# Expert-routed gated block followed by a BitNet feed-forward with Hadamard transform

A Trainium2 kernel in raw Bass, and a series of changes to it. Each change is traced through the code, then its result is given.

The kernel sorts 2048 tokens by expert, gathers their rows into `xs`, and applies a normalised, gated expert product to 19 work items. It then runs a feed-forward over 16 tiles of 128 rows, with quantised activations, gate, up and down products, and a Hadamard mixing step. Each engine has its own instruction stream: TensorE multiplies and transposes into eight PSUM banks, the scalar and vector engines normalise, round and multiply, and SP issues loads and the transposing DMAs `turn_x` and `turn_y`. Tiles pass through the feed-forward as a software pipeline, with most buffers holding two slots chosen by `t % 2`. All order between engines comes from counting semaphores, and the vector engine orders its own dependent steps with `Steps` on `dve_step`.

## The inputs

The reference program's inputs, by name, type and shape:

~~~text
x: float32 [4, 512, 512]
itok_BxS_13_99985: int32 [4, 512]
ctx_2048: float32 [4, 512, 512]
g_xattn: float32 [1]
g_ffn: float32 [1]
L0_ffn_w_gate: float32 [2048, 512]
L0_ffn_w_up: float32 [2048, 512]
L0_ffn_w_down: float32 [512, 2048]
~~~

## The kernel

This version passes the check below. Parts that the changes do not touch are left out, as marked.

~~~python
from contextlib import ExitStack
import concourse.bass as bass
from concourse import mybir
F32 = mybir.dt.float32
F32R = mybir.dt.float32r
BF16 = mybir.dt.bfloat16
I32 = mybir.dt.int32
I8 = mybir.dt.int8
ALU = mybir.AluOpType
ACT = mybir.ActivationFunctionType
AX_X = mybir.AxisListType.X
P = 128
T = 2048
D = 512
F = 2048
E = 4
NT = T // P
DC = D // P
FC = F // P
NQ = F // 512
VOCAB = 25000
PER_EXPERT = VOCAB // E
NI = NT + E - 1
N_LEAD = 6
LN_EPS = 1e-5
Q_EPS = 1e-5
QB = 128.0
MAGIC = 12582912.0
HAD_SCALE = float(F) ** -0.5
C_TRI, C_SUM, C_RANK = 0, P // 2, P
C_IOTA, C_ID, C_H, C_ONE = P, 2 * P, 3 * P, 4 * P
C_TOK, C_ROW = 5 * P, 5 * P + NT
C_PART, C_N = 5 * P + 2 * NT, 5 * P + 2 * NT + 4
FIRST = 2
def ds(i, n=1):
    return bass.ds(i, n)
class Steps:
    def __init__(self, eng, sem, base=0):
        self.eng, self.sem, self.base, self.n = eng, sem, base, 0
    def did(self, ins):
        ins.then_inc(self.sem, 1)
        self.n += 1
        return self.n
    def wait(self, number=None):
        self.eng.wait_ge(self.sem, self.base + (self.n if number is None else number))
def gated_moe_bitnet_kernel(nc, x, ids, ctxt, wgate, wup, wdown, gates, consts, out):
    with ExitStack() as persistent:
        def sb(name, shape, dt, stack=persistent):
            return stack.enter_context(nc.sbuf_tensor(name, shape, dt))
        def sem(name):
            return persistent.enter_context(nc.semaphore(name))
        cst = sb("cst", [P, C_N], F32)
        ident = cst[:, C_ID:C_ID + P]
        had = cst[:, C_H:C_H + P]
        tri_bf = cst[:, C_TRI:C_TRI + P // 2].bitcast(BF16)
        one_bf = cst[:, C_SUM:C_SUM + P // 2].bitcast(BF16)
        xs = sb("xs", [P, NT, D], F32)
        wq = sb("wq", [P, 3, DC * F], BF16)
# ... lines 59 to 87 left out
        early = ExitStack()
        stage = sb("stage", [P, 4, 4 * D], F32, early)
        ct_hi = sb("ct_hi", [P, E * DC, D], F32R, early)
        ct_lo = sb("ct_lo", [P, E * DC, D], F32R, early)
# ... lines 92 to 109 left out
        lo_f = sb("lo_f", [P, NT], F32, early)
        iota_bf = sb("iota_bf", [P, P], BF16, early)
        pick_part = sb("pick_part", [P, NT, 2, NT], BF16, early)
        order_part = sb("order_part", [P, 2, NT], F32, early)
        start = sb("start", [P, E + 1], F32, early)
        start_i = sb("start_i", [P, E], I32, early)
        cut_i = sb("cut_i", [P, E], I32, early)
        cut = sb("cut", [P, E], F32, early)
        cut_row = sb("cut_row", [P, E], F32, early)
        cut_place = sb("cut_place", [P, E], F32, early)
        tile_e = sb("tile_e", [P, NT], F32, early)
        place_e = sb("place_e", [P, NT], F32, early)
        base_mask = sb("base_mask", [P, NT], F32, early)
        cut_mask = sb("cut_mask", [P, 3, 4], F32, early)
        weight = sb("weight", [P, NI], F32, early)
        tile_tab = sb("tile_tab", [P, NI], I32, early)
        exp_tab = sb("exp_tab", [P, NI], I32, early)
        xT_whole = [wq[:, 0, 2 * D * k:2 * D * (k + 1)].bitcast(F32) for k in range(FIRST)]
        def w8(w, c):
            if w == 2 and c == 3:
                return stage[:, 2, F // 2:F // 2 + F // 4].bitcast(I8)
            slot = c + 1 if w == 2 else c
            return wq[:, min(w + 1, 2), slot * F:slot * F + F // 2].bitcast(I8)
        early.close()
        late = ExitStack()
        xqT = sb("xqT", [P, 2, DC, P], BF16, late)
        sg = sb("sg", [P, 2, 512], F32, late)
        prod = sb("prod", [P, 2, FC, P], F32, late)
        bfly = sb("bfly", [P, FC, P], F32, late)
        mixed = sb("mixed", [P, 2, 3, FC // 2, P], F32, late)
        mT = sb("mT", [P, 2, 4, P], F32, late)
        ident_bf = sb("ident_bf", [P, P], BF16, late)
        yT_end = sb("yT_end", [P, NQ, 4, P], BF16, late)
        y = sb("y", [P, 2, F], F32, late)
        yq = sb("yq", [P, 2, F], BF16, late)
        y8 = sb("y8", [P, 2, 512], I8, late)
        yqT = sb("yqT", [P, NQ, 4, P], BF16, late)
        ymax_part = sb("ymax_part", [P, 2, 4], F32, late)
        ymax = sb("ymax", [P, 2], F32, late)
        yamax = sb("yamax", [P, 2], F32, late)
        yrec = sb("yrec", [P, 2], F32, late)
        yqs = sb("yqs", [P, 2], F32, late)
        out_s = sb("out_s", [P, NT], F32, late)
        res = sb("res", [P, 2, D], F32, late)
        late.close()
        bank = [persistent.enter_context(nc.psum_tensor(f"bank{b}", [P, 512], F32)) for b in range(8)]
        ps_xT, ps_h, ps_aT, ps_y, ps_rank, ps_order, ps_wsum = (bank[b] for b in (0, 1, 2, 3, 4, 5, 6))
        ps_y_last = bank[4]
        ps_gate, ps_up, ps_mT, ps_had, ps_down = bank[0], (bank[1], bank[2]), (bank[3], bank[5]), bank[4], (bank[6], bank[7])
        end_had = (ps_had, ps_up[0])
        first_h, first_xT = (ps_h, bank[4]), (ps_xT, bank[5])
        first_gate, first_up = (bank[7], bank[4]), (bank[5], bank[6])
        ps_down_last, ps_yT = bank[0], (bank[2], bank[5], bank[3], bank[4])
        in_ids, in_small, in_gate = sem("in_ids"), sem("in_small"), sem("in_gate")
        iota_set = sem("iota_set")
        in_rank, rank_bank_set = sem("in_rank"), sem("rank_bank_set")
        in_slot = [sem(f"in_slot{c}") for c in range(4)]
        gathered = [sem(f"gathered{t}") for t in range(7)]
        dve_step, pool_step, act_step = sem("dve_step"), sem("pool_step"), sem("act_step")
        member_set, rank_done, picks_set, order_done, order_set = map(
            sem, ("member_set", "rank_done", "picks_set", "order_done", "order_set"))
        tables_set, tanh_done = sem("tables_set"), sem("tanh_done")
        ct_hi_set, ct_lo_set = sem("ct_hi_set"), sem("ct_lo_set")
        stats_set, rstd_set, xn_set = sem("stats_set"), sem("rstd_set"), sem("xn_set")
        xT_done, xT_hi_set, xT_lo_set = sem("xT_done"), sem("xT_hi_set"), sem("xT_lo_set")
        h_done, sil_set, act_set = sem("h_done"), sem("sil_set"), sem("act_set")
        aT_done, aT_hi_set, aT_lo_set = sem("aT_done"), sem("aT_hi_set"), sem("aT_lo_set")
        y_done, item_done = sem("y_done"), sem("item_done")
        wabs_set, wsum_done = sem("wabs_set"), sem("wsum_done")
        wscale_set, wround_set, wq_set = sem("wscale_set"), sem("wround_set"), sem("wq_set")
# ... lines 180 to 198 left out
        W_DRAM = (wgate, wup, wdown)
        @block.sync
        def _(sp):
            sp.dma_start(idt[:, :], ids).then_inc(in_ids, 16)
            sp.dma_start(cst[:, 0:C_RANK], consts[:, 0:C_RANK]).then_inc(in_rank, 16)
            sp.dma_start(cst[:, C_RANK:C_N], consts[:, C_RANK:C_N]).then_inc(in_small, 16)
            sp.dma_start(gate_in[:, :], gates).then_inc(in_gate, 16)
            for e in range(E):
                if e == E - 1:
                    sp.wait_ge(gathered[1], 16)
                sp.dma_start(stage[:, e, :], ctxt[:, e, :]).then_inc(in_slot[e], 16)
            for w in range(3):
                for c in range(4):
                    if w == 0:
                        sp.wait_ge(ct_lo_set, c + 1)
                        sp.wait_ge(h_done, FIRST)
                    else:
                        sp.wait_ge(wround_set, 4 * (w - 1) + c + 1)
                    sp.dma_start(stage[:, c, :], W_DRAM[w][:, c, :]).then_inc(in_slot[c], 16)
            sp.wait_ge(wround_set, 9)
            def turn_x(t):
                sp.wait_ge(xq_set, t + 1)
                if t >= 1:
                    sp.wait_ge(gate_done, NQ * (t - 1) + 1)
                if t >= 2:
                    sp.wait_ge(up_done, NQ * (t - 1))
                sp.dma_start_transpose(xqT[:, t % 2, :, :], xq[:, t % 2, :]).then_inc(xqT_set, 16)
            def turn_y(t, m):
                if t == NT - 2:
                    sp.wait_ge((yq_end_set, yq_end_act)[m // 2], m % 2 + 1)
                else:
                    sp.wait_ge(yq_set, t * NQ + (m + 1))
                if t >= 1:
                    sp.wait_ge(down_done, (t - 1) * NQ + (m + 1))
                sp.dma_start_transpose(yqT[:, m, :, :], yq[:, t % 2, 512 * m:512 * (m + 1)]).then_inc(yqT_set[m], 16)
            turn_x(0)
            for t in range(NT + 1):
                if t >= 4:
                    turn_y(t - 4, 3)
                if t >= 3:
                    turn_y(t - 3, 0)
                    turn_y(t - 3, 1)
                if t + 1 < NT:
                    turn_x(t + 1)
                if t >= 3:
                    turn_y(t - 3, 2)
            turn_y(NT - 3, 3)
            for m in range(NQ):
                turn_y(NT - 2, m)
# ... lines 248 to 350 left out
        def _(pe):
# ... lines 352 to 371 left out
            spin_x = cst[:, C_IOTA:C_IOTA + 2 * P].bitcast(BF16)
            pe.wait_ge(in_small, 16)
            def spin(count):
                for _ in range(count):
                    nc.tensor.matmul(bank[7][:, :], spin_w, spin_x, start=True, stop=True)
            def expert_of(k):
                return pe.value_load(exp_tab[0:1, ds(k)], min_val=0, max_val=E - 1)
            def product(bank_, lhs_hi, lhs_lo, e, done):
# ... lines 380 to 385 left out
                last.then_inc(done, 1)
            def first_product(k, between=None):
                e = expert_of(k)
                pe.wait_ge(ct_hi_set, e + 1)
                pe.wait_ge(xT_hi_set, k + 1)
                for c in range(DC):
                    if c == DC // 2 and between is not None:
                        between()
                    last = nc.tensor.matmul(first_h[k][:, :], xT_whole[k][:, c * P:(c + 1) * P],
                                            stage[:, ds(e), c * D:(c + 1) * D], start=(c == 0), stop=(c == DC - 1))
                last.then_inc(h_done, 1)
            def x_transposes(k, b):
                pe.wait_ge(xn_set, k + 1)
                f32_transposes(first_xT[k] if k < FIRST else ps_xT, lambda c: xn[:, b, c * P:(c + 1) * P], xT_done)
            def up_product(k, b):
                e = expert_of(k)
# ... lines 402 to 405 left out
                product(ps_h, xT_hi[:, :], xT_lo[:, :], e, h_done)
            def a_transposes(k):
                pe.wait_ge(act_set, k + 1)
                f32_transposes(ps_aT, lambda c: act[:, c * P:(c + 1) * P], aT_done)
            def down_product(k, bank_=ps_y):
                e = expert_of(k)
                if k < FIRST:
                    pe.wait_ge(ct_lo_set, e + 1)
                pe.wait_ge(aT_hi_set, k + 1)
                pe.wait_ge(aT_lo_set, k + 1)
                product(bank_, aT_hi[:, :], aT_lo[:, :], e, y_done)
            spin(18)
            pe.wait_ge(stats_set, 1)
            spin(5)
            x_transposes(0, 0)
            spin(4)
            pe.wait_ge(tables_set, 1)
            first_product(0, lambda: x_transposes(1, 1))
            first_product(1, lambda: a_transposes(0))
            x_transposes(2, 0)
            down_product(0)
            a_transposes(1)
            def first_gate_up(n):
                if n == 0:
                    pe.wait_ge(xqT_set, 16)
                    pe.wait_ge(wq_set, 8)
                if n >= 2:
                    pe.wait_ge(sg_set, n - 1)
                for c in range(DC):
                    last = nc.tensor.matmul(first_gate[n % 2][:, :], xqT[:, 0, c, :],
                                            wq[:, 0, c * F + 512 * n:c * F + 512 * (n + 1)],
                                            start=(c == 0), stop=(c == DC - 1))
                last.then_inc(gate_done, 1)
# ... lines 439 to 445 left out
            for k in range(2, NI):
                up_product(k, k % 2)
                if k + 1 < NI:
                    x_transposes(k + 1, 1 - k % 2)
                if k == NI - 3:
                    first_gate_up(1)
# ... lines 452 to 459 left out
                if k % 5 == 3 and k // 5 < 3:
                    pe.wait_ge(wabs_set, k // 5 * 4 + 4)
                    nc.tensor.matmul(ps_wsum[:, 0:4], cst[:, C_ONE:C_ONE + P],
                                     wabs[:, :], start=True, stop=True).then_inc(wsum_done, 1)
            def gate_up(t, b, n):
# ... lines 465 to 499 left out
            def body(t, b, gu=True, had_=True, down=True, down_last=True):
                for n in range(NQ):
                    y_quarter, t_down, b_down = (down, t - 3, 1 - b) if n == 3 else (down_last, t - 4, b)
                    m = (n - 3) % NQ
                    opening = isinstance(t, int) and t == 2 and n == 0
                    if had_ and not opening:
                        mix_transposes(t - 2, b, n)
                    if gu:
                        if isinstance(t, int) and t == 1 and n == 1:
                            down_product(NI - 1)
                        gate_up(t, b, n)
                    if opening:
                        mix_transposes(t - 2, b, n)
                    if had_:
                        q = (t - 2) * NQ + n
                        if not (isinstance(q, int) and q == 0):
                            pe.wait_ge(y_set, q)
                        hadamard(t - 2, n, ps_had)
                    if y_quarter:
                        if m == 0 and not (isinstance(t, int) and t < 5):
                            pe.wait_ge(res_set, t - 4)
                        down_product_int(t_down, b_down, m)
# ... lines 522 to 526 left out
            def drain():
                Z, A, B, C = NT - 4, NT - 3, NT - 2, NT - 1
# ... lines 529 to 582 left out
                                            start=True, stop=True)
                last.then_inc(yT_done, 1)
            for t in range(1, 4):
                if t == 3:
                    pe.wait_ge(wq_set, 12)
                body(t, t % 2, had_=t >= 2, down=t >= 3, down_last=False)
            with pe.Fori(2, NT // 2 - 1) as pair:
                for b in range(2):
                    t = pair * 2
                    body(t + b, b)
            for t in range(NT - 2, NT):
                body(t, t % 2)
            drain()
        @block.scalar
        def _(act_e):
            act_e.wait_ge(in_small, 16)
            nc.scalar.activation(iota_bf[:, :], cst[:, C_IOTA:C_IOTA + P], ACT.Copy).then_inc(iota_set, 1)
            act_e.wait_ge(in_gate, 16)
            nc.scalar.activation(tanh_g[:, :], gate_in[:, :], ACT.Tanh).then_inc(tanh_done, 1)
            nc.scalar.activation(item_var[:, :], gate_in[:, :], ACT.Silu).then_inc(act_step, 1)
            act_e.wait_ge(pick_tile_set, 1)
            act_e.wait_ge(in_small, 16)
            nc.scalar.activation(pick_part[:, :, 1, :], pick_tile[:, :, :], ACT.Copy,
                                 scale=cst[:, C_PART:C_PART + 1]).then_inc(row_picks_set, 1)
            def ct_upper(e):
                act_e.wait_ge(in_slot[e], 16)
                nc.scalar.activation(ct_hi[:, e * DC:(e + 1) * DC, :].rearrange("p c n -> p (c n)"), stage[:, e, :],
                                     ACT.Copy).then_inc(ct_hi_set, 1)
            def x_upper(k, b):
                act_e.wait_ge(xT_done, k + 1)
                nc.scalar.activation(xT_whole[k] if k < FIRST else xT_hi[:, :],
                                     (first_xT[k] if k < FIRST else ps_xT)[:, :], ACT.Copy).then_inc(xT_hi_set, 1)
            def silu_h(k):
                act_e.wait_ge(h_done, k + 1)
                nc.scalar.activation(sil, (first_h[k] if k < FIRST else ps_h)[:, :], ACT.Silu).then_inc(sil_set, 1)
            def a_upper(k):
                act_e.wait_ge(aT_done, k + 1)
                nc.scalar.activation(aT_hi[:, :], ps_aT[:, :], ACT.Copy).then_inc(aT_hi_set, 1)
            def weight_abs(w, c):
                act_e.wait_ge(in_slot[c], w * 16 + 32)
                if w == 2:
                    act_e.wait_ge(wq_set, 4 + c + 1)
                nc.scalar.activation(wq[:, 2, c * F:(c + 1) * F], stage[:, c, :], ACT.Abs,
                                     accum_out=wabs[:, c:c + 1]).then_inc(wabs_set, 1)
            def weight_round(w, c):
                act_e.wait_ge(wscale_set, w + 1)
                if w == 2 and c == 3:
                    act_e.wait_ge(wround_set, 11)
                nc.scalar.activation(w8(w, c), stage[:, c, :], ACT.Copy,
                                     scale=wscale[:, w:w + 1]).then_inc(wround_set, 1)
            for e in range(E - 1):
# ... lines 634 to 639 left out
            def ln_normalise(t, b):
                act_e.wait_ge(frstd_set, t + 1)
                nc.scalar.activation(xn2[:, b, :], xs[:, ds(t), :].rearrange("p a n -> p (a n)"), ACT.Identity,
                                     scale=ffn_rstd[:, b:b + 1], bias=ffn_shift[:, b:b + 1]).then_inc(xn2_set, 1)
            def ln_round(t, b):
                act_e.wait_ge(xqs_set, t + 1)
                nc.scalar.activation(xn2[:, b, :], xn2[:, b, :], ACT.Copy, bias=MAGIC,
                                     scale=xqs[:, b:b + 1]).then_inc(xround_set, 1)
# ... lines 648 to 694 left out
            def y_widen(t, b, m):
                act_e.wait_ge(yround_set, t * NQ + m + 1)
                nc.scalar.activation(yq[:, b, 512 * m:512 * (m + 1)], y8[:, m % 2, :], ACT.Copy).then_inc(yq_set, 1)
            def mT_evacuate(t, n):
                q = t * NQ + n
                act_e.wait_ge(mT_done, q + 1)
                if not (isinstance(q, int) and q < 2):
                    act_e.wait_ge(had_done, q - 1)
                nc.scalar.activation(mT[:, n % 2, :, :].rearrange("p c m -> p (c m)"), ps_mT[n % 2][:, :],
                                     ACT.Copy).then_inc(mT_set, 1)
            def y_evacuate(t, b, n, bank_):
                act_e.wait_ge(had_done, t * NQ + n + 1)
                nc.scalar.activation(y[:, b, 512 * n:512 * (n + 1)], bank_[:, :], ACT.Copy).then_inc(y_set, 1)
            def body(t, b, gu=True, had_=True, rnd=True, rnd_last=True, xt=True):
                for n in range(NQ):
                    rounding, t_rnd, b_rnd = (rnd, t - 3, 1 - b) if n >= 1 else (rnd_last, t - 4, b)
                    m = (n - 1) % NQ
                    if had_:
                        mT_evacuate(t - 2, n)
                    if rounding and n != 1:
                        y_round(t_rnd, b_rnd, m)
                    if gu:
                        q = t * NQ + n
                        act_e.wait_ge(gate_done, q + 1)
                        if not (isinstance(q, int) and q < 2):
                            act_e.wait_ge(prod_set, q - 1)
                        if n == 0:
                            act_e.wait_ge(factors_set, t + 1)
                        nc.scalar.activation(sg[:, n % 2, :], ps_gate[:, :], ACT.Silu,
                                             scale=gate_s[:, b:b + 1]).then_inc(sg_set, 1)
                    if rounding and n == 1:
                        act_e.wait_ge(yqs_set, t_rnd + 1)
                        y_round(t_rnd, b_rnd, m)
                    if rounding:
                        y_widen(t_rnd, b_rnd, m)
                    if isinstance(t, int) and t == 1:
                        if n == 0:
                            ln_round(2, 0)
                            ln_normalise(3, 1)
                    elif isinstance(t, int) and t == 2:
                        if n == 0:
                            ln_round(3, 1)
                    elif xt and n == 0:
                        ln_normalise(t + 1, 1 - b)
                    elif xt and n == 2:
                        ln_round(t + 1, 1 - b)
                    if had_:
                        y_evacuate(t - 2, b, n, ps_had)
            def end_integers(t, m, i):
                b = t % 2
                if i % 2 == 0:
                    act_e.wait_ge(yqs_set, t + 1)
                if i < 2:
                    act_e.wait_ge(yq_set, (NT - 2) * NQ)
                else:
                    act_e.wait_ge(yq_end_act, i - 1)
                nc.scalar.activation(y8[:, i % 2, :], y[:, b, 512 * m:512 * (m + 1)], ACT.Copy,
                                     scale=yqs[:, b:b + 1]).then_inc(yround_set, 1)
                act_e.wait_ge(yround_set, (NT - 2) * NQ + i + 1)
                act_e.wait_ge(yqT_set[m], t * 16 - 16)
                nc.scalar.activation(yq[:, b, 512 * m:512 * (m + 1)], y8[:, i % 2, :],
                                     ACT.Copy).then_inc(yq_end_act, 1)
            def drain():
                Z, A, B, C = NT - 4, NT - 3, NT - 2, NT - 1
                def integers(t, m):
                    y_round(t, t % 2, m)
                    y_widen(t, t % 2, m)
                mT_evacuate(B, 0)
                mT_evacuate(B, 1)
                integers(Z, 3)
                y_evacuate(B, B % 2, 0, end_had[0])
                y_evacuate(B, B % 2, 1, end_had[1])
                act_e.wait_ge(yqs_set, A + 1)
                integers(A, 0)
                mT_evacuate(B, 2)
                mT_evacuate(B, 3)
                integers(A, 1)
                y_evacuate(B, B % 2, 2, end_had[0])
                y_evacuate(B, B % 2, 3, end_had[1])
                integers(A, 2)
                mT_evacuate(C, 0)
                mT_evacuate(C, 1)
                integers(A, 3)
                y_evacuate(C, C % 2, 0, end_had[0])
                mT_evacuate(C, 2)
                y_evacuate(C, C % 2, 1, end_had[1])
                mT_evacuate(C, 3)
                end_integers(B, 2, 0)
                y_evacuate(C, C % 2, 2, end_had[0])
                end_integers(B, 3, 1)
                y_evacuate(C, C % 2, 3, end_had[1])
                end_integers(C, 1, 2)
                end_integers(C, 3, 3)
                for m in (1, 3):
                    act_e.wait_ge(yT_done, m + 1)
                    nc.scalar.activation(yT_end[:, m, :, :].rearrange("p g t -> p (g t)"), ps_yT[m][:, :],
                                         ACT.Copy).then_inc(yT_act_set, 1)
            for t in range(1, 4):
                body(t, t % 2, had_=t >= 2, rnd=t >= 3, rnd_last=False, xt=t >= 3)
# ... lines 794 to 797 left out
            for t in range(NT - 2, NT):
                body(t, t % 2, xt=t < NT - 1)
                if t == NT - 2:
                    nc.scalar.activation(ident_bf[:, :], ident, ACT.Copy).then_inc(ident_set, 1)
            drain()
        @block.vector
        def _(dve):
            tt, ts, stt = nc.vector.tensor_tensor, nc.vector.tensor_scalar, nc.vector.scalar_tensor_tensor
            st = Steps(dve, dve_step)
            dve.wait_ge(in_ids, 16)
            for e in range(1, E):
                st.did(ts(member[:, e, :], idt[:, :], float(PER_EXPERT * e), None, ALU.is_ge))
            st.did(nc.vector.memset(incl[:, :], 1.0))
            nc.vector.memset(ps_order[:, 63:64], 0.0).then_inc(rank_bank_set, 1)
            st.wait()
            st.did(ts(member[:, 0, :], member[:, 1, :], -1.0, 1.0, ALU.mult, ALU.add))
            for e in range(1, E - 1):
                last = tt(member[:, e, :], member[:, e, :], member[:, e + 1, :], ALU.subtract)
            last.then_inc(member_set, 1)
            def ct_lower(e):
                dve.wait_ge(ct_hi_set, e + 1)
                hi = ct_hi[:, e * DC:(e + 1) * DC, :].rearrange("p c n -> p (c n)")
                lo = ct_lo[:, e * DC:(e + 1) * DC, :].rearrange("p c n -> p (c n)")
                tt(lo, stage[:, e, :], hi.bitcast(F32), ALU.subtract).then_inc(ct_lo_set, 1)
            dve.wait_ge(rank_done, 1)
            st.did(nc.vector.tensor_tensor_scan(excl[:, :], incl[:, :], ps_order[:, 63:127], 0.0, ALU.mult, ALU.add))
            st.wait()
            pl = place[:, :, :].rearrange("p e t -> p (e t)")
            st.did(tt(pl, ps_rank[:, 0:64], excl[:, :], ALU.add))
            st.wait()
            st.did(tt(pl, pl, member[:, :, :].rearrange("p e t -> p (e t)"), ALU.mult))
            st.wait()
            with nc.allow_low_precision(reason="whole numbers below T"):
                st.did(nc.vector.tensor_reduce(pos_i[:, :], place[:, :, :].rearrange("p e t -> p t e"), AX_X, ALU.add))
            st.wait()
            hi_step = st.did(ts(hi_i[:, :], pos_i[:, :], 7, None, ALU.logical_shift_right))
            lo_step = st.did(ts(lo_i[:, :], pos_i[:, :], P - 1, None, ALU.bitwise_and))
            st.wait(hi_step)
            dve.wait_ge(in_small, 16)
            tt(pick_tile[:, :, :], cst[:, C_IOTA:C_IOTA + NT].unsqueeze(1).to_broadcast([P, NT, NT]),
               hi_i[:, :].unsqueeze(2).to_broadcast([P, NT, NT]), ALU.is_equal).then_inc(pick_tile_set, 1)
            st.wait(lo_step)
            st.did(nc.vector.tensor_copy(lo_f[:, :], lo_i[:, :]))
            st.wait()
            dve.wait_ge(iota_set, 1)
            def row_picks(half):
                for t in range(NT // 2 * half, NT // 2 * (half + 1)):
                    last = ts(pick_row[:, t, :], iota_bf[:, :], lo_f[:, t:t + 1], None, ALU.is_equal)
                last.then_inc(picks_set, 1)
            row_picks(0)
            dve.wait_ge(pick_tile_set, 1)
            tt(pick_part[:, :, 0, :], pick_tile[:, :, :],
               cst[:, C_IOTA:C_IOTA + NT].unsqueeze(2).to_broadcast([P, NT, NT]), ALU.mult).then_inc(picks_set, 1)
            row_picks(1)
            dve.wait_ge(order_done, 1)
            st.did(nc.vector.tensor_copy(order_part[:, :, :].rearrange("p a t -> p (a t)"), ps_wsum[:, 0:2 * NT]))
            st.wait()
            stt(order[:, :], order_part[:, 0, :], float(P), order_part[:, 1, :], ALU.mult,
                ALU.add).then_inc(order_set, 1)
            row0 = cst[:, C_ROW:C_ROW + NT]
            places = cst[:, C_TOK:C_TOK + NT]
            part = cst[:, C_PART:C_PART + 1]
            firsts = excl[:, :].rearrange("p (e t) -> p e t", e=E)[:, :, 0]
            st.did(nc.vector.tensor_copy(start[:, 0:E], firsts))
            st.did(nc.vector.memset(start[:, E:E + 1], float(T)))
            st.did(nc.vector.tensor_copy(start_i[:, :], firsts))
            st.wait()
            st.did(ts(cut_i[:, :], start_i[:, :], 7, None, ALU.logical_shift_right))
# ... lines 866 to 889 left out
            L, X = N_LEAD, N_LEAD + E - 1
# ... lines 891 to 898 left out
            st.did(copy(tile_tab[:, L:X], cut[:, 1:E]))
            copy(tile_tab[:, X:NI], cst[:, C_IOTA + L:C_IOTA + NT]).then_inc(tables_set, 1)
            dve.wait_ge(tables_set, 1)
            def tile_of(k):
# ... lines 903 to 905 left out
            def rows(tau):
                return xs[:, ds(tau), :].rearrange("p a n -> p (a n)")
            def stats(k, b, s, tau=None):
# ... lines 909 to 911 left out
                nc.vector.memset(spacer[:, :], 0.0)
                nc.vector.bn_aggr(item_mv[:, b, :], item_stats[:, b, :]).then_inc(stats_set, 1)
            def normalise(k, b, tau=None):
                tau = tile_of(k) if tau is None else tau
# ... lines 916 to 919 left out
            def x_lower(k, b):
                dve.wait_ge(xT_hi_set, k + 1)
                tt(xT_lo[:, :], ps_xT[:, :], xT_hi[:, :].bitcast(F32), ALU.subtract).then_inc(xT_lo_set, 1)
            def act_mul(k):
                dve.wait_ge(sil_set, k + 1)
                tt(act, (first_h[k] if k < FIRST else ps_h)[:, :], sil, ALU.mult).then_inc(act_set, 1)
# ... lines 926 to 954 left out
            def ln_stats(t, b, s):
                s.did(nc.vector.bn_stats(ffn_stats[:, b, :], rows(t)))
            def ln_aggregate(t, b, s):
                s.wait()
                nc.vector.memset(spacer[:, :], 0.0)
                nc.vector.bn_aggr(ffn_mv[:, b, :], ffn_stats[:, b, :]).then_inc(fstats_set, 1)
            def ln_max(t, b, s):
                dve.wait_ge(xn2_set, t + 1)
# ... lines 963 to 967 left out
            def ln_reciprocal(t, b):
                dve.wait_ge(xamax_set, t + 1)
                nc.vector.reciprocal(xrec[:, b:b + 1], xamax[:, b:b + 1]).then_inc(xrec_set, 1)
            def ln_quantise(t, b):
                dve.wait_ge(xround_set, t + 1)
                if not (isinstance(t, int) and t < 2):
                    dve.wait_ge(xqT_set, t * 16 - 16)
                ts(xq[:, b, :], xn2[:, b, :], MAGIC, QB - 1, ALU.subtract, ALU.min).then_inc(xq_set, 1)
            def weight_scale(w):
# ... lines 977 to 981 left out
                st.wait()
                nc.vector.reciprocal(wscale[:, own], wmean[:, own]).then_inc(wscale_set, 1)
            def weight_clip(w, c):
                j = 4 * w + c
# ... lines 986 to 989 left out
            def ln_scale_first(t, b):
                step = ln_max(t, b, st)
                ln_clip(b, st, step)
                ln_reciprocal(t, b)
                dve.wait_ge(xrec_set, t + 1)
                ts(xqs[:, b:b + 1], xrec[:, b:b + 1], QB, 1.0, ALU.mult, ALU.mult).then_inc(xqs_set, 1)
            def multiply(t, b, n):
                dve.wait_ge(sg_set, t * NQ + (n + 1))
                dve.wait_ge(up_done, t * NQ + (n + 1))
                up = first_up if isinstance(t, int) and t == 0 else ps_up
                tt(prod[:, b, 4 * n:4 * n + 4, :].rearrange("p c m -> p (c m)"), up[n % 2][:, :],
                   sg[:, n % 2, :], ALU.mult).then_inc(prod_set, 1)
# ... lines 1002 to 1007 left out
            def levels(n, part):
                st.did(butterfly_part(0, n, 0, part))
                return st.did(butterfly_part(0, n, 1, part))
# ... lines 1011 to 1087 left out
            def y_max(t, b, part, quarters, s):
                first, end = quarters
                dve.wait_ge(y_set, t * NQ + end)
                return s.did(nc.vector.tensor_reduce(ymax_part[:, b, part:part + 1], y[:, b, 512 * first:512 * end],
                                                     AX_X, ALU.max, apply_absolute_value=True))
            def y_max_all(b, s, part_step, parts=2):
                s.wait(part_step)
                return s.did(nc.vector.tensor_reduce(ymax[:, b:b + 1], ymax_part[:, b, 0:parts], AX_X, ALU.max))
            def y_clip(t, b, s, max_step):
                dve.wait_ge(factors_set, t + 1)
                s.wait(max_step)
                ts(yamax[:, b:b + 1], ymax[:, b:b + 1], up_s[:, ds(t)], Q_EPS, ALU.mult, ALU.max).then_inc(yamax_set, 1)
            def y_reciprocal(t, b):
                dve.wait_ge(yamax_set, t + 1)
                nc.vector.reciprocal(yrec[:, b:b + 1], yamax[:, b:b + 1]).then_inc(yrec_set, 1)
            def finish(t, b, bank_=None):
                dve.wait_ge(down_done, t * NQ + NQ)
                dve.wait_ge(res_free, t + 1)
                stt(res[:, b, :], (ps_down[b] if bank_ is None else bank_)[:, :], out_s[:, ds(t)], rows(t), ALU.mult, ALU.add).then_inc(res_set, 1)
            def body(t, b, s, gu=True, bf=True, ym=True, rnd=True, fin=True, ln=True, ln2=True):
                o = 1 - b
                for n in range(NQ):
                    if ln and n == 2:
                        ln_reciprocal(t + 1, o)
                    if ln and n == 3:
                        ln_quantise(t + 1, o)
                    if isinstance(t, int) and t == 2 and n == 1:
                        ln_quantise(3, 1)
                    if rnd and n == 0 and gu:
                        y_step = y_max(t - 3, o, 1, (2, 4), s)
                    if bf:
                        if n == 0:
                            dve.wait_ge(prod_set, (t - 1) * NQ + NQ)
                        else:
                            s.wait(bfly_step)
                        if n == 2 and not (isinstance(t, int) and t < 3):
                            dve.wait_ge(mT_done, (t - 3) * NQ + NQ)
                        if n < 3:
                            s.did(butterfly(o, n, 0))
                    if rnd and n == 0 and not gu:
                        y_step = y_max(t - 3, o, 1, (2, 4), s)
                    if rnd and n == 1:
                        y_reciprocal(t - 3, o)
                    if fin and n == 3:
                        finish(t - 4, b)
                    if bf:
                        if n == 3:
                            butterfly(o, n, 1).then_inc(mixed_set, 1)
                        else:
                            bfly_step = s.did(butterfly(o, n, 1))
                    if rnd and n == 0:
                        y_step = y_max_all(o, s, y_step)
                    if ln and n == 1:
                        max_step = ln_max(t + 1, o, s)
                    if ln2 and n == 3:
                        ln_stats(t + 2, b, s)
                    if ym and n == 2:
                        y_max(t - 2, b, 0, (0, 2), s)
                    if gu:
                        multiply(t, b, n)
                    if ln and n == 1:
                        ln_clip(o, s, max_step)
                    if ln2 and n == 3:
                        ln_aggregate(t + 2, b, s)
                    if rnd and n == 0:
                        y_clip(t - 3, o, s, y_step)
# ... lines 1154 to 1168 left out
            def drain():
                Z, A, B, C = NT - 4, NT - 3, NT - 2, NT - 1
                c = C % 2
                dve.wait_ge(prod_set, C * NQ + NQ)
                st.did(butterfly(c, 0, 0))
                step = y_max(A, A % 2, 1, (2, 4), st)
                level = st.did(butterfly(c, 0, 1))
                end_scales(A, step, 2)
                for n in (1, 2):
                    st.wait(level)
                    if n == 2:
                        dve.wait_ge(mT_done, A * NQ + NQ)
                    st.did(butterfly(c, n, 0))
                    last = butterfly(c, n, 1)
                    level = st.did(last)
                st.wait(level)
                butterfly(c, 3, 1).then_inc(mixed_set, 1)
                dve.wait_ge(mixed_set, NT)
                tt(mixed[:, c, 0, :, :], mixed[:, c, 0, :, :], mixed[:, c, 2, :, :], ALU.add).then_inc(last_sum_set, 1)
                y_max(B, B % 2, 0, (0, 2), st)
                step = y_max(B, B % 2, 1, (2, 4), st)
                end_scales(B, step, 2)
                dve.wait_ge(yqs_set, B + 1)
                for m in range(2):
                    y_integers(B, B % 2, m)
                finish(Z, Z % 2)
                for p in range(NQ):
                    dve.wait_ge(y_set, C * NQ + p + 1)
                    n = p
                    step = st.did(nc.vector.tensor_reduce(ymax_part[:, c, p:p + 1], y[:, c, 512 * n:512 * (n + 1)],
                                                          AX_X, ALU.max, apply_absolute_value=True))
                end_scales(C, step, NQ)
                dve.wait_ge(yqs_set, C + 1)
                for m in (0, 2):
                    y_integers(C, c, m)
                finish(A, A % 2)
                for m in (0, 2):
                    dve.wait_ge(yT_done, m + 1)
                    nc.vector.tensor_copy(yT_end[:, m, :, :].rearrange("p g t -> p (g t)"),
                                          ps_yT[m][:, :]).then_inc(yT_dve_set, 1)
                finish(B, B % 2)
                finish(C, c, ps_down_last)
            def flags(t):
                return dict(gu=t < NT, bf=1 <= t <= NT, ym=2 <= t < NT, rnd=3 <= t, fin=4 <= t,
                            ln=3 <= t < NT - 1, ln2=t < NT - 2)
            ln_scale_first(2, 0)
            multiply(1, 1, 0)
            st.wait(level_b)
            level = levels(1, 1)
            update(NI - 1)
            ln_quantise(2, 0)
            dve.wait_ge(item_done, NI)
            st.wait(level)
            st.did(butterfly(0, 2, 0))
            multiply(1, 1, 1)
            level = st.did(butterfly(0, 2, 1))
            multiply(1, 1, 2)
            st.wait(level)
            butterfly(0, 3, 1).then_inc(mixed_set, 1)
            dve.wait_ge(wq_set, 12)
            multiply(1, 1, 3)
            ln_scale_first(3, 1)
            for t in range(2, 4):
                before = st.n
                body(t, t % 2, st, **flags(t))
            base, per = st.n, st.n - before
            with dve.Fori(2, NT // 2 - 1) as pair:
                for b in range(2):
                    t = pair * 2
                    s = Steps(dve, dve_step, (t + (b - 4)) * per + base)
                    body(t + b, b, s)
                    assert s.n == per, s.n
            st.n += (NT - 6) * per
            for t in range(NT - 2, NT):
                body(t, t % 2, st, **flags(t))
            drain()
def constants():
    import numpy as np
# ... lines 1247 to 1250 left out
    def half_words(a):
        return (np.ascontiguousarray(a, np.float32).view(np.uint32) >> 16).astype(np.uint16).view(np.float32)
    c[:, C_ID:C_ID + P] = np.eye(P)
    c[:, C_H:C_H + P] = h
    c[:, C_TRI:C_TRI + P // 2] = half_words(np.triu(np.ones((P, P)), 1))
    c[:, C_SUM:C_SUM + P // 2] = half_words(np.ones((P, P)))
    c[:, C_ONE:C_ONE + P] = 1.0
    c[:, C_IOTA:C_IOTA + P] = np.arange(P)
    c[:, C_TOK:C_TOK + NT] = P * np.arange(NT) + np.arange(P)[:, None]
    c[:, C_ROW:C_ROW + NT] = P * np.arange(NT)
    c[:, C_PART] = np.arange(P)
    return c
def kernel(x, itok_BxS_13_99985, ctx_2048, g_xattn, g_ffn, L0_ffn_w_gate, L0_ffn_w_up, L0_ffn_w_down):
    import numpy as np
    import concourse.bacc as bacc
    from concourse.bass_utils import run_bass_kernel_spmd
    def rows_in_chunks(a, parts):
        return a.reshape(parts, P, -1).transpose(1, 0, 2)
    x = np.asarray(x)
    shape = x.shape
    ctx_t = np.asarray(ctx_2048).transpose(0, 2, 1)
    arrays = {
# ... lines 1273 to 1278 left out
        "gates_dram": np.tile(np.concatenate([np.asarray(g_xattn), np.asarray(g_ffn)]), (P, 1)),
# ... lines 1280 to 1283 left out
    aps = [nc.dram_tensor(n, a.shape, mybir.dt.from_np(a.dtype), kind="ExternalInput").ap()
           for n, a in arrays.items()]
    out = nc.dram_tensor("out_dram", (T, D), F32, kind="ExternalOutput").ap()
# ... lines 1287 to 1290 left out
~~~

## The check

Each version is built for the chip and then run in the instruction-level simulator with its race detector on. The run must end, and the outputs must be finite and agree with the reference within bounds. A version can fail by a data race (a PSUM bank conflict among them), a semaphore race, a deadlock, NaN or inf, wrong values, a read of memory that it has not written, or a refusal by the build. The simulator fills memory that was never written with NaN and refuses most reads of bytes that still belong to an earlier tile.

## Change 1, to the kernel above

~~~diff
--- before.py
+++ after.py
@@ -161,7 +161,6 @@
         first_gate, first_up = (bank[7], bank[4]), (bank[5], bank[6])
         ps_down_last, ps_yT = bank[0], (bank[2], bank[5], bank[3], bank[4])
         in_ids, in_small, in_gate = sem("in_ids"), sem("in_small"), sem("in_gate")
-        iota_set = sem("iota_set")
         in_rank, rank_bank_set = sem("in_rank"), sem("rank_bank_set")
         in_slot = [sem(f"in_slot{c}") for c in range(4)]
         gathered = [sem(f"gathered{t}") for t in range(7)]
@@ -418,9 +417,10 @@
             pe.wait_ge(stats_set, 1)
             spin(5)
             x_transposes(0, 0)
-            spin(4)
+            x_transposes(1, 1)
+            spin(2)
             pe.wait_ge(tables_set, 1)
-            first_product(0, lambda: x_transposes(1, 1))
+            first_product(0)
             first_product(1, lambda: a_transposes(0))
             x_transposes(2, 0)
             down_product(0)
@@ -595,8 +595,6 @@
             drain()
         @block.scalar
         def _(act_e):
-            act_e.wait_ge(in_small, 16)
-            nc.scalar.activation(iota_bf[:, :], cst[:, C_IOTA:C_IOTA + P], ACT.Copy).then_inc(iota_set, 1)
             act_e.wait_ge(in_gate, 16)
             nc.scalar.activation(tanh_g[:, :], gate_in[:, :], ACT.Tanh).then_inc(tanh_done, 1)
             nc.scalar.activation(item_var[:, :], gate_in[:, :], ACT.Silu).then_inc(act_step, 1)
@@ -819,6 +817,8 @@
                 hi = ct_hi[:, e * DC:(e + 1) * DC, :].rearrange("p c n -> p (c n)")
                 lo = ct_lo[:, e * DC:(e + 1) * DC, :].rearrange("p c n -> p (c n)")
                 tt(lo, stage[:, e, :], hi.bitcast(F32), ALU.subtract).then_inc(ct_lo_set, 1)
+            dve.wait_ge(in_small, 16)
+            st.did(nc.vector.tensor_copy(iota_bf[:, :], cst[:, C_IOTA:C_IOTA + P]))
             dve.wait_ge(rank_done, 1)
             st.did(nc.vector.tensor_tensor_scan(excl[:, :], incl[:, :], ps_order[:, 63:127], 0.0, ALU.mult, ALU.add))
             st.wait()
@@ -833,13 +833,11 @@
             hi_step = st.did(ts(hi_i[:, :], pos_i[:, :], 7, None, ALU.logical_shift_right))
             lo_step = st.did(ts(lo_i[:, :], pos_i[:, :], P - 1, None, ALU.bitwise_and))
             st.wait(hi_step)
-            dve.wait_ge(in_small, 16)
             tt(pick_tile[:, :, :], cst[:, C_IOTA:C_IOTA + NT].unsqueeze(1).to_broadcast([P, NT, NT]),
                hi_i[:, :].unsqueeze(2).to_broadcast([P, NT, NT]), ALU.is_equal).then_inc(pick_tile_set, 1)
             st.wait(lo_step)
             st.did(nc.vector.tensor_copy(lo_f[:, :], lo_i[:, :]))
             st.wait()
-            dve.wait_ge(iota_set, 1)
             def row_picks(half):
                 for t in range(NT // 2 * half, NT // 2 * (half + 1)):
                     last = ts(pick_row[:, t, :], iota_bf[:, :], lo_f[:, t:t + 1], None, ALU.is_equal)
~~~

The change moves the copy into `iota_bf` from the scalar engine to the vector engine, dropping `iota_set`, and issues `x_transposes(1, 1)` before the wait on `tables_set` instead of inside `first_product(0)`. Two things are to be checked: whether the `dve_step` waits order the write of `iota_bf` before `row_picks` reads it, and whether `xn_set` reaches 2 without `first_product(0)` and only after `bank[5]` is free.

The new `st.did(nc.vector.tensor_copy(iota_bf[:, :], cst[:, C_IOTA:C_IOTA + P]))` adds one to `dve_step` and one to `st.n`, behind `dve.wait_ge(in_small, 16)`. `row_picks` follows the `st.wait()` after the copy into `lo_f`, which asks for every step counted so far. That total cannot be reached while the `iota_bf` copy is outstanding. `pick_tile` still stands behind the `in_small` wait, and the scalar engine keeps its own before `pick_part`.

`first_product(0)` called `x_transposes(1, 1)` at `c == DC // 2`, after two matmuls; its only increment, `last.then_inc(h_done, 1)`, came after all four, and `spin` increments nothing. No TensorE increment therefore moves across the wait for `xn_set` 2, which is fed as before the edit.

`bank[5]` is also `ps_order`, read by the scan. TensorE has already waited for `stats_set` 1, raised by the `bn_aggr` in `stats`. That function is defined below `dve.wait_ge(tables_set, 1)`, so its instructions follow the scan and the `st.wait()` behind it. The scan's read is over before the transposes write.

Verdict: it passes the check.

Result: the version passed the check.

## Change 2, on top of change 1

~~~diff
--- before.py
+++ after.py
@@ -729,8 +729,7 @@
                         if n == 0:
                             ln_round(2, 0)
                             ln_normalise(3, 1)
-                    elif isinstance(t, int) and t == 2:
-                        if n == 0:
+                        if n == 1:
                             ln_round(3, 1)
                     elif xt and n == 0:
                         ln_normalise(t + 1, 1 - b)
@@ -1109,8 +1108,6 @@
                         ln_reciprocal(t + 1, o)
                     if ln and n == 3:
                         ln_quantise(t + 1, o)
-                    if isinstance(t, int) and t == 2 and n == 1:
-                        ln_quantise(3, 1)
                     if rnd and n == 0 and gu:
                         y_step = y_max(t - 3, o, 1, (2, 4), s)
                     if bf:
@@ -1226,6 +1223,7 @@
             dve.wait_ge(wq_set, 12)
             multiply(1, 1, 3)
             ln_scale_first(3, 1)
+            ln_quantise(3, 1)
             for t in range(2, 4):
                 before = st.n
                 body(t, t % 2, st, **flags(t))
~~~

The change moves `ln_round(3, 1)` on the scalar engine from the body of `t == 2` to quarter 1 of `t == 1`, and moves `ln_quantise(3, 1)` to directly after `ln_scale_first(3, 1)`. Two things are to be checked: whether the scalar engine at `t == 2` enters no other branch of the shortened chain, and whether `xqs_set` reaches 4 without scalar work issued after `ln_round(3, 1)`.

The scalar loop calls `body(t, t % 2, had_=t >= 2, rnd=t >= 3, rnd_last=False, xt=t >= 3)`, so `xt` is False at `t == 2`. What is left of the chain tests `elif xt and n == 0` and `elif xt and n == 2`, and neither is entered there.

`ln_round(3, 1)` waits for `xqs_set` 4. The increment for tile 3 is the last line of `ln_scale_first(3, 1)`, which the vector engine issues after `multiply(1, 1, 2)` and `multiply(1, 1, 3)`. `multiply(1, 1, 2)` waits for `sg_set` 1 * 4 + 3 = 7. Tile 0 accounts for four of these, and quarters 0 and 1 of `t == 1` bring the count to 6. The moved `ln_round(3, 1)` follows the Silu of quarter 1, and the seventh Silu, in quarter 2, is behind it in the same stream.

So the scalar engine holds for `xqs_set` 4 with `sg_set` at 6. The vector engine holds in `multiply(1, 1, 2)` for 7, and `ln_scale_first(3, 1)` behind it is never issued. Neither can move.

Verdict: it deadlocks.

Result: the version deadlocked.

~~~text
DeadlockException: Deadlock detected!
simulate(): machine quiescent with 22 timeline(s) still parked — deadlock:
  Core 0: DVE waits for ACT, ACT waits for PL, PL waits for DVE.
  The program has branches, so an instruction said to be still to come may never run.
  Core 0: DVE is stuck at I-6044 (EventSemaphore, just before kernel.py:997): sg_set (Sem164) is 6 and must be >= 7. ACT I-4617 (Activation, kernel.py:721) would add 1, but c
~~~

## Change 3, on top of change 1

~~~diff
--- before.py
+++ after.py
@@ -1109,8 +1109,6 @@
                         ln_reciprocal(t + 1, o)
                     if ln and n == 3:
                         ln_quantise(t + 1, o)
-                    if isinstance(t, int) and t == 2 and n == 1:
-                        ln_quantise(3, 1)
                     if rnd and n == 0 and gu:
                         y_step = y_max(t - 3, o, 1, (2, 4), s)
                     if bf:
@@ -1226,6 +1224,7 @@
             dve.wait_ge(wq_set, 12)
             multiply(1, 1, 3)
             ln_scale_first(3, 1)
+            ln_quantise(3, 1)
             for t in range(2, 4):
                 before = st.n
                 body(t, t % 2, st, **flags(t))
~~~

The change moves `ln_quantise(3, 1)` on the vector engine from quarter 1 of the body of `t == 2` to directly after `ln_scale_first(3, 1)`, leaving `ln_round(3, 1)` where it was. Two things are to be checked: whether the scalar engine reaches `ln_round(3, 1)` without anything the vector engine does in `body(2)`, and whether `xq[:, 1, :]` is overwritten only after `turn_x(1)` has read it.

At `t == 2`, `n == 0` the scalar engine waits for `mT_done` 1, then for `gate_done` 9, `prod_set` 7 and `factors_set` 3 before its ninth Silu, then for `xqs_set` 4 in `ln_round(3, 1)`. `multiply(1, 1, 3)` has brought `prod_set` to 8, and `ln_scale_first(3, 1)` supplies `xqs_set` 4; both precede the moved call. The call now jumps ahead of two butterflies of tile 1, counted in `dve_step`, and of `multiply(2, 0, 0)`. That multiply waits for `sg_set` 9, so in the version it starts from the ninth Silu already ran without it. Tile 0's `mixed_set` and tile 2's `ln_quantise(2, 0)` also come earlier. `ln_round(3, 1)` is reached.

`xq[:, 1, :]` last held tile 1, and the call keeps `dve.wait_ge(xqT_set, t * 16 - 16)`, which is 32. `turn_x(0)` and `turn_x(1)` add 16 each. `turn_x(2)` waits for `gate_done` 5, a product of tile 1 that consumes what `turn_x(1)` wrote, so its increments cannot fill the 32 early. At 32 the transpose of slot 1 has finished reading.

Verdict: it passes the check.

Result: the version passed the check.
